# A change to a kernel

A Trainium2 kernel in Tile. Each change is traced through the code before it is run; then its result is given, and at the end why.

## The reference

~~~python
import numpy as np
import jax
import jax.numpy as jnp
def _softmax(x, axis=-1):
    return jax.nn.softmax(x, axis=axis)
def _gelu(x):
    return jax.nn.gelu(x, approximate=True)
def _silu(x):
    return jax.nn.silu(x)
def _sigmoid(x):
    return jax.nn.sigmoid(x)
def _layernorm(x, axis=-1, eps=1e-5):
    m = jnp.mean(x, axis=axis, keepdims=True)
    v = jnp.var(x, axis=axis, keepdims=True)
    return (x - m) / jnp.sqrt(v + eps)
def _scatter_add(tgt, idx, src, axis=0):
    return tgt.at[idx].add(src)
def _segment_sum(src, seg, n):
    return jax.ops.segment_sum(src, seg, n)
kernel_name = 'mk_adj_resnorm_d1_adj_256_13a3ee'
def setup_inputs(seed: int = 0):
    np.random.seed(seed)
    _w = jnp.asarray
    def _rec_inputs():
        import jax
        import jax.numpy as jnp
        _gk = jax.random.key(seed)
        x = 7.22e-05 + 1 * jax.random.normal(jax.random.fold_in(_gk, 1), (8, 4096, 256), jnp.float32)
        _w = (1.0 + jnp.arange(4096, dtype=jnp.float32)) ** -0.5
        _w = _w / _w.mean()
        _pij = jnp.clip(0.00195312 * _w[:, None] * _w[None, :], 0.0, 1.0)
        _a = jax.random.uniform(jax.random.fold_in(_gk, 2), (4096, 4096)) < _pij
        _a = jnp.logical_or(_a, jnp.swapaxes(_a, -1, -2))
        _a = jnp.logical_or(_a, jnp.eye(4096, dtype=bool))
        _af = _a.astype(jnp.float32)
        _af = _af * jax.random.uniform(jax.random.fold_in(_gk, 3), (4096, 4096), jnp.float32, 0.05, 0.119748)
        adj = _af
        return x, adj
    x, adj = _rec_inputs()
    def _L0_gnn_setup():
        import jax, jax.numpy as jnp
        import numpy as np
        B, N, F_IN, F_OUT = (8, 4096, 256, 256)
        key = jax.random.key(seed)
        k1, k2, k3 = jax.random.split(key, 3)
        H = jax.random.normal(k1, (B, N, F_IN), dtype=jnp.float32)
        W = jax.random.normal(k2, (F_IN, F_OUT), dtype=jnp.float32) * (1.0 / np.sqrt(F_IN))
        A = jax.random.normal(k3, (N, N), dtype=jnp.float32) * (1.414 * np.sqrt(2.0 / (N + N)))
        return {'H': H, 'W': W, 'A': A}
    _L0_gnn_all = _L0_gnn_setup()
    _L0_gnn_in = {k: v for k, v in _L0_gnn_all.items() if k in ('W', )}
    del _L0_gnn_all
    return {
        "x": x,
        "adj": adj,
        "L0_gnn_W": _L0_gnn_in["W"],
    }
def reference(x, adj, L0_gnn_W):
    import jax
    import jax.numpy as jnp
    def _L0_gnn_ref(H, W, A):
        import jax, jax.numpy as jnp
        import numpy as np
        B, N, F_IN, F_OUT = (8, 4096, 256, 256)
        HW = jnp.einsum('bnf,fo->bno', H, W)
        A_norm = jax.nn.relu((A + A.T) * 0.5)
        D = jnp.sum(A_norm, axis=1)
        D_safe = jnp.where(D > 0, D, 1.0)
        d_inv_sqrt = jnp.where(D > 0, D_safe ** (-0.5), 0.0)
        DAD = d_inv_sqrt[:, None] * A_norm * d_inv_sqrt[None, :]
        L_norm = jnp.eye(N, dtype=H.dtype) - DAD
        out = jnp.einsum('nm,bmo->bno', L_norm, HW)
        return jax.nn.relu(out)
    x = _layernorm(x + _L0_gnn_ref(x, L0_gnn_W, adj), axis=-1)
    return x
~~~

## The kernel

This version passes the check below. Parts that the changes do not touch are left out, as marked.

~~~python
from contextlib import ExitStack, nullcontext
import numpy as np
import concourse.bass as bass
import concourse.tile as tile
from concourse import mybir
from concourse.masks import make_identity
from concourse._compat import with_exitstack
F32 = mybir.dt.float32
AF = mybir.ActivationFunctionType
ALU = mybir.AluOpType
AX = mybir.AxisListType
BF16 = mybir.dt.bfloat16
I32 = mybir.dt.int32
U32 = mybir.dt.uint32
U8 = mybir.dt.uint8
UNITS = [
    (
        [(6, 6), (4, 14), (4, 28), (4, 20), (2, 34), (2, 12), (0, 0), (2, 4)],
        [(66, 2, 42), (204, 2, 24), (131, 2, 38), (37, 2, 40), (14, 2, 26), (13, 2, 0), (107, 2, 18), (30, 2, 32), (151, 2, 2)],
        (2, 36),
        [
            [(-1, 0, 0, 4)],
# ... lines 23 to 353 left out
SEQ = [*range(1, 10), 0, *range(10, 16)]
HUBS = [2] * 16
# ... lines 356 to 363 left out
):
    nc = tc.nc
    B, N, F = x.shape
    FO = w.shape[1]
    P = 128
    S = 512
    A = S // P
    NS = N // S
    NB = N // P
    FC = F // P
    G = B * FO
    NU = NB // 2
    Q = 64
    E = 32
    QU = P // E
    NE = 2 * QU
    HOLD = 10
    RING = 12
    TAIL = 4
    EPS = 1e-5
    FIRST = NE + 7
    NM = max(FIRST, *(len(kinds) for _, kinds, *_ in UNITS))
    NC = G // S
    M1 = NB + 1
    L = P // 2
    T = 2
    BLOCKS = [[1, NB - 2], *([T * u, T * u + 1] for u in range(1, NU - 1)), [NB - 1]]
    ALONE = 3
    def blocks(u):
        return len(BLOCKS[u])
    def woven(w):
        return 0 < w < NB // T - 1
    def rows_of(ap, m, bs=slice(None)):
        if not woven(m // T):
            return ap[bs, m * P : (m + 1) * P, :].rearrange("b p f -> p b f")
        return pair_of(ap, m // T, bs)[:, :, m % T, :]
    def pair_of(ap, w, bs):
        return ap[bs, w * T * P : (w + 1) * T * P, :].rearrange("b (p t) f -> p b t f", t=T)
    def firsts(u):
        return min(len(UNITS[u][1]), FIRST - NE)
    def groups(mask):
        return [g for g in range(NE) if mask >> g & 1]
    def halves_of(u):
        singles, kinds, (n, first), *_ = UNITS[u]
        runs = [(1 << g, n, at) for g, (n, at) in enumerate(singles)] + kinds
        runs.append(((1 << QU * blocks(u)) - 1, n, first))
        at = {k + i: mask for mask, n, k in runs for i in range(n)}
        assert sorted(at) == list(range(len(at))) and len(at) == sum(n for _, n, _ in runs)
        return [(at[2 * t], at.get(2 * t + 1, 0)) for t in range((len(at) + 1) // 2)]
    halves = [halves_of(u) for u in range(NU)]
    tiles = [len(h) for h in halves]
    def owner(u, t):
        top, bottom = halves[u][t]
        if top & (top - 1) == 0 and bottom & (bottom - 1) == 0:
            return ALONE
        m = top | bottom
        return 2 if m & 15 and m >> QU else int(m >> QU > 0)
    tmax = max(tiles)
    const = ctx.enter_context(tc.tile_pool(name="const", bufs=1))
    dram = ctx.enter_context(tc.tile_pool(name="dram", bufs=1, space=bass.MemoryType.DRAM))
    ident = const.tile([P, P], F32, name="ident")
    make_identity(nc, ident)
    w_sb = const.tile([P, FC, FO], F32, name="w_sb")
    nc.scalar.dma_start(w_sb, w.rearrange("(c p) o -> p c o", p=P))
    uses = const.tile([P, NB, N // E], U8, name="uses")
    part = const.tile([P, NB, NS], F32, name="part")
    neg_half = const.tile([P, NB], F32, name="neg_half")
    nc.vector.memset(neg_half, -0.5)
    e = const.tile([P, NB], F32, name="e")
    r = const.tile([P, NB], F32, name="r")
    minus_r = const.tile([P, NB], F32, name="minus_r")
    a_dram = dram.tile([NS * N + 1, S], F32, name="a_dram")
    g_dram = dram.tile([N + 1, G], F32, name="g_dram")
    psum = ctx.enter_context(tc.tile_pool(name="psum", bufs=4, space=bass.MemoryType.PSUM))
    ipool = ctx.enter_context(tc.tile_pool(name="ipool", bufs=2))
    zero = ipool.tile([NB, P], F32, tag="wide_0", name="zero", bufs=1)
# ... lines 440 to 442 left out
    def region(i, j):
        return a_dram[(i * NS + j) * S : (i * NS + j + 1) * S, :].rearrange("(p a) s -> p a s", a=A)
    lower = const.tile([P, P], BF16, name="lower")
    ones = const.tile([P, P], BF16, name="ones")
# ... lines 447 to 450 left out
    iota_q = const.tile([P, P], BF16, name="iota_q")
# ... lines 452 to 454 left out
    iota_p = const.tile([P, 1], F32, name="iota_p")
# ... lines 456 to 458 left out
    jval = const.tile([P, NB], F32, name="jval")
# ... lines 460 to 462 left out
    carry = const.tile([P, NM, M1], BF16, name="carry")
    nc.vector.memset(carry, 1.0)
    nc.vector.memset(carry[:, :, 0:1], 0.0)
    NT = NE + NM
# ... lines 467 to 476 left out
    def start_of(u, g, size):
        m = BLOCKS[u][g // QU]
        return (m // A * S * S + m % A * P + g % QU * E * (size == E)) // size
# ... lines 480 to 499 left out
    tables = const.tile([P, ends[-1]], I32, name="tables")
# ... lines 501 to 509 left out
    own = const.tile([P, NE, 2], F32, name="own")
# ... lines 511 to 514 left out
    over = const.tile([P, NU], F32, name="over")
    kinds_in = [const.tile([P, NM, M1], BF16, name=f"kinds_in_{n}") for n in range(2)]
    ahead_of = [const.tile([P, NM, M1], BF16, name=f"ahead_of_{n}") for n in range(2)]
    for n in range(2):
        nc.vector.memset(kinds_in[n][:, :, 0:1], 0.0)
    plan = {}
    def wide(k, name):
        return ipool.tile([P, NM, NB], F32, tag=name, name=f"{name}_{k}", bufs=1)
    def match(n, u, pat, k, masks, by):
        full = [P, k, NB]
        f = wide(f"{u}_{n}", "wide_0")[:, :k]
        beside = wide(f"{u}_{n}", "wide_1")[:, :k].bitcast(I32)
        nc.vector.tensor_tensor(
            beside, pat.unsqueeze(1).to_broadcast(full), masks.unsqueeze(2).to_broadcast(full), ALU.bitwise_and
# ... lines 529 to 532 left out
        best = ipool.tile([P, NB], F32, tag="best", name=f"best_{u}_{n}", bufs=1)
        nc.vector.tensor_reduce(best, f.rearrange("p k m -> p m k"), AX.X, ALU.max)
        nc.vector.tensor_scalar(best, best, 0.5, None, ALU.max)
        nc.vector.tensor_tensor(
            kinds_in[n][:, :k, 1:], f, best.unsqueeze(1).to_broadcast(full), ALU.is_equal
# ... lines 538 to 547 left out
    def patterns(u):
        def t(shape, name, dtype=F32, **kw):
            return ipool.tile(shape, dtype, tag=name, name=f"{name}_{u}", **kw)
        def weave(out, pairs_of, by):
            nc.vector.scalar_tensor_tensor(out, pairs_of[:, :, 1], by, pairs_of[:, :, 0], ALU.mult, ALU.add)
        used = wide(f"used_{u}", "wide_0").rearrange("p k m -> p (k m)")[:, : NE * NB]
        used = used.rearrange("p (s m) -> p s m", m=NB)
        nb = blocks(u)
# ... lines 556 to 563 left out
        for n, b in spans:
            diag = used[:, :, BLOCKS[u][b] : BLOCKS[u][b] + n]
            nc.vector.tensor_tensor(diag, diag, own[:, :, b : b + n], ALU.max)
        if HUBS[u]:
            nc.vector.memset(used[:, :, : HUBS[u]], 0.0)
        halved = wide(f"two_{u}", "wide_1")
        two = halved[:, :QU]
        weave(two, used.rearrange("p (b h) m -> p b h m", h=2), 2.0)
# ... lines 572 to 580 left out
        match(0, u, code, k, beyond[:, u, :k], weight[:, NM - k :])
        plan[u] = pat, code
    def ranks(n, k, q):
        nc.tensor.matmul(
            q, lhsT=ones, rhs=ahead_of[n][:, :k], start=True, stop=False, skip_group_check=True
        )
        nc.tensor.matmul(
            q[:, :, :NB],
            lhsT=lower,
            rhs=kinds_in[n][:, :k, 1:],
            start=False,
            stop=True,
            skip_group_check=True,
        )
    def count(u, q):
        k = NE + firsts(u)
        ranks(0, k, q[:, : k * M1].rearrange("p (k m) -> p k m", m=M1))
    def place(u, q):
        pat, code = plan[u]
        n = firsts(u)
        k, kk = NE + n, len(UNITS[u][1])
        q = q[:, : k * M1].rearrange("p (k m) -> p k m", m=M1)
        full = [P, k, NB]
        fits, at = wide(f"fits_{u}", "wide_0")[:, :k], wide(f"at_{u}", "wide_1")[:, :k]
        nc.vector.tensor_tensor(
            fits, q[:, :, :NB], limit[:, u, :k].unsqueeze(2).to_broadcast(full), ALU.is_le
# ... lines 607 to 610 left out
        def small(name):
            return ipool.tile([P, NM], F32, tag=name, name=f"{name}_{u}", bufs=1)
        left, begin = small("left"), small("begin")
        if n:
            nc.vector.tensor_tensor(begin[:, :n], q[:, NE:, NB], limit[:, u, NE:k], ALU.min)
        yield
        nc.vector.tensor_tensor(fits, fits, kinds_in[0][:, :k, 1:], ALU.mult)
        nc.vector.tensor_tensor(at, at, fits, ALU.mult)
        slot = ipool.tile([P, NB], F32, tag="slot", name=f"slot_{u}", bufs=3)
        nc.vector.tensor_reduce(slot, at.rearrange("p k m -> p m k"), AX.X, ALU.add)
        if n:
            nc.vector.tensor_sub(left[:, :n], limit[:, u, NE:k], begin[:, :n])
            nc.vector.tensor_add(begin[:, :n], begin[:, :n], base[:, u, NE:k])
        if kk > n:
            nc.vector.tensor_copy(left[:, n:kk], limit[:, u, k : NE + kk])
            nc.vector.tensor_copy(begin[:, n:kk], base[:, u, k : NE + kk])
        by = ipool.tile([P, NM], F32, tag="by", name=f"by_{u}", bufs=1)
        if kk:
            nc.vector.scalar_tensor_tensor(by[:, :kk], left[:, :kk], 0.0, weight[:, NM - kk :], ALU.is_gt, ALU.mult)
        yield
        taken = ipool.tile([P, NB], F32, tag="none", name=f"taken_{u}", bufs=1)
        nc.vector.tensor_scalar(taken, slot, 0.0, 512.0, ALU.is_gt, ALU.mult)
        open_ = ipool.tile([P, NB], I32, tag="open", name=f"open_{u}", bufs=1)
        nc.vector.tensor_add(open_, taken, code)
        match(1, u, open_, kk, beyond[:, u, NE : NE + kk], by[:, :kk])
        plan[u] = pat, slot, left, begin
    def count_more(u, q):
        k = len(UNITS[u][1])
        ranks(1, k, q[:, : k * M1].rearrange("p (k m) -> p k m", m=M1))
    def place_more(u, q):
        pat, slot, left, begin = plan[u]
        k = len(UNITS[u][1])
        q = q[:, : k * M1].rearrange("p (k m) -> p k m", m=M1)[:, :, :NB]
        full = [P, k, NB]
        fits, at = wide(f"fits2_{u}", "wide_0")[:, :k], wide(f"at2_{u}", "wide_1")[:, :k]
        nc.vector.tensor_tensor(fits, q, left[:, :k].unsqueeze(2).to_broadcast(full), ALU.is_le)
        nc.vector.tensor_tensor(at, q, begin[:, :k].unsqueeze(2).to_broadcast(full), ALU.add)
        nc.vector.tensor_tensor(fits, fits, kinds_in[1][:, :k, 1:], ALU.mult)
        nc.vector.tensor_tensor(at, at, fits, ALU.mult)
        more = ipool.tile([P, NB], F32, tag="best", name=f"more_{u}", bufs=1)
        nc.vector.tensor_reduce(more, at.rearrange("p k m -> p m k"), AX.X, ALU.add)
        nc.vector.tensor_add(slot, slot, more)
        none = ipool.tile([P, NB], F32, tag="none", name=f"none2_{u}", bufs=1)
        nc.vector.tensor_scalar(none, slot, 0.0, None, ALU.is_equal)
        rest = ipool.tile([P, M1], BF16, tag="rest", name=f"rest_{u}", bufs=2)
        nc.vector.memset(rest[:, 0:1], 0.0)
        nc.vector.scalar_tensor_tensor(rest[:, 1:], pat, 0.0, none, ALU.is_gt, ALU.mult)
        before = ipool.tile([P, M1], BF16, tag="before", name=f"before_{u}", bufs=2)
        nc.vector.tensor_tensor_scan(before, carry[:, 0], rest, 0.0, ALU.mult, ALU.add)
        plan[u] = slot, rest, before
        yield
    def count_rest(u, q):
        _, rest, before = plan[u]
        nc.tensor.matmul(q, lhsT=ones, rhs=before, start=True, stop=False, skip_group_check=True)
        nc.tensor.matmul(
            q[:, :NB], lhsT=lower, rhs=rest[:, 1:], start=False, stop=True, skip_group_check=True
        )
    def place_rest(u, q):
        slot, rest, _ = plan[u]
        room, first = (n * L for n in UNITS[u][2])
        nc.vector.tensor_scalar(over[:, u : u + 1], q[:, NB : NB + 1], float(room), None, ALU.is_gt)
        fits = ipool.tile([P, NB], F32, tag="best", name=f"fits1_{u}", bufs=1)
        nc.vector.scalar_tensor_tensor(fits, q[:, :NB], float(room), rest[:, 1:], ALU.is_le, ALU.mult)
        pos = ipool.tile([P, NB], F32, tag="pos1", name=f"pos1_{u}", bufs=1)
        nc.vector.scalar_tensor_tensor(pos, q[:, :NB], float(first), fits, ALU.add, ALU.mult)
        yield
        nc.vector.tensor_add(slot, slot, pos)
        ip = ipool.tile([P, NB], I32, tag="open", name=f"ip_{u}", bufs=1)
        nc.vector.tensor_scalar(ip, slot, -1.0, None, ALU.add)
        digit = ipool.tile([P, NB], I32, tag="digit", name=f"digit_{u}", bufs=1)
        at = ipool.tile([P, 2, NB], F32, tag="at", name=f"at_{u}", bufs=3)
        nc.vector.tensor_single_scalar(digit, ip, 7, ALU.arith_shift_right)
        nc.vector.tensor_copy(at[:, 0], digit)
        nc.vector.tensor_single_scalar(digit, ip, P - 1, ALU.bitwise_and)
        nc.vector.tensor_copy(at[:, 1], digit)
        plan[u] = at
    def spread(u, hot, val):
        at, n = plan[u], tiles[u]
        plan[u] = hot, val
        for m in range(0, NB, NB // 4):
            ms = slice(m, m + NB // 4)
            nc.vector.tensor_tensor(
                hot[:, ms],
                iota_q.unsqueeze(1).to_broadcast([P, NB // 4, P]),
                at[:, 1, ms].unsqueeze(2).to_broadcast([P, NB // 4, P]),
                ALU.is_equal,
            )
            if m % (NB // 2):
                yield
        inn = val[:, :, 1, :n]
        nc.vector.tensor_tensor(
            inn,
            iota_q[:, :n].unsqueeze(1).to_broadcast([P, NB, n]),
            at[:, 0, :].unsqueeze(2).to_broadcast([P, NB, n]),
            ALU.is_equal,
        )
        yield
        nc.vector.tensor_tensor(
            val[:, :, 0, :n], inn, jval.unsqueeze(2).to_broadcast([P, NB, n]), ALU.mult
        )
        yield
        nc.vector.tensor_scalar(inn, inn, iota_p, None, ALU.mult)
    def collect(u, pl):
        hot, val = plan[u]
        for m in range(NB):
            nc.tensor.matmul(
                pl,
                lhsT=hot[:, m],
                rhs=val[:, m, :, : tiles[u]],
                start=(m == 0),
                stop=(m == NB - 1),
                skip_group_check=True,
            )
            yield
    def index(u, pl):
        t = tiles[u]
        def small(name, dtype=F32, bufs=1):
            return ipool.tile([P, tmax], dtype, tag=name, name=f"{name}_{u}", bufs=bufs)[:, :t]
        low, gi = small("low"), small("gi", U32, 3)
        nc.vector.tensor_scalar(low, pl[:, 1, :], float(N), None, ALU.add)
        nc.vector.scalar_tensor_tensor(gi, pl[:, 0, :], float(P), low, ALU.mult, ALU.add)
        four, at, ai = small("four", I32), small("row"), small("ai", U32, 3)
        nc.vector.tensor_copy(four, pl[:, 0, :])
        nc.vector.tensor_single_scalar(four, four, 2, ALU.arith_shift_right)
        nc.vector.tensor_copy(at, four)
        nc.vector.scalar_tensor_tensor(at, at, float(NS * S - A), pl[:, 0, :], ALU.mult, ALU.add)
        nc.vector.scalar_tensor_tensor(at, pl[:, 1, :], float(A), at, ALU.mult, ALU.add)
        ts = slice(tiles_at[u], tiles_at[u] + t)
        nc.vector.scalar_tensor_tensor(low, at, 0.0, offset_of[:, ts], ALU.is_lt, ALU.mult)
        nc.vector.tensor_scalar(at, at, float(NS * N), None, ALU.add)
        if u == 0:
            other = ipool.tile([P, t], U32, tag="other", name="other", bufs=1)
            step = start_of(0, QU, P) - start_of(0, 0, P)
            also = small("also")
            nc.vector.tensor_scalar(also, at, float(NS * N), float(step), ALU.is_lt, ALU.mult)
            nc.vector.tensor_tensor(also, also, low, ALU.add)
            nc.vector.scalar_tensor_tensor(other, at, float(S // P), also, ALU.mult, ALU.add)
        nc.vector.tensor_tensor(at, at, scale_of[:, ts], ALU.mult)
        nc.vector.tensor_tensor(ai, at, low, ALU.add)
        plan[u] = (gi, ai, other) if u == 0 else (gi, ai)
    def run(steps):
        for _ in steps:
            pass
    with (
        tc.tile_pool(name="adj", bufs=4) as blocks_pool,
        tc.tile_pool(name="sym", bufs=3) as spool,
        tc.tile_pool(name="xin", bufs=2) as xpool,
        tc.tile_pool(name="stat1", bufs=2) as stat1,
        ExitStack() as holds,
    ):
        hpool = {
            m: holds.enter_context(tc.tile_pool(name=f"hold_{m}", bufs=1)) for m in range(NB - HOLD, NB)
        }
        strips = holds.enter_context(tc.tile_pool(name="strips", bufs=10))
        def load_adj(i, j):
            t = blocks_pool.tile([P, A, S], F32, tag="adj", name=f"adj_{i}_{j}")
            for w in range(A // T):
                lo = i * S + w * T * P
                order = "(p t) s -> p t s" if woven(lo // (T * P)) else "(t p) s -> p t s"
                nc.sync.dma_start(
                    t[:, w * T : (w + 1) * T], adj[lo : lo + T * P, j * S : (j + 1) * S].rearrange(order, t=T)
                )
            return t
        def columns(j, a):
            lo = a // T * T * P
            return slice(lo + a % T, lo + T * P, T) if woven((j * A + a) // T) else slice(a * P, (a + 1) * P)
        def symmetrise(i, j, tij, tji, sym):
            for a in range(A):
                pt = psum.tile([P, S], F32, tag="b0", name=f"tr_{i}_{j}_{a}")
                for c in range(A):
                    ins = nc.tensor.transpose(pt[:, c * P : (c + 1) * P], tji[:, c, columns(i, a)], ident)
                done_pe.append(ins.ins)
                ways = [woven(j * A // T + w) for w in range(A // T)]
                runs = [(0, S, ways[0])] if ways[0] == ways[1] else [(w * T * P, (w + 1) * T * P, ways[w]) for w in range(2)]
                for lo, hi, way in runs:
                    new, old, out_ = pt[:, lo:hi], tij[:, a, lo:hi], sym[:, a, lo:hi]
                    if way:
                        old = old.rearrange("p (w k t) -> p w t k", t=T, k=P)
                        new, out_ = (v.rearrange("p (w t k) -> p w t k", t=T, k=P) for v in (new, out_))
                    nc.vector.tensor_add(out_, new, old)
                yield
        def keep(i, j, sym, diag):
            nc.scalar.activation(sym, sym, AF.Relu, scale=0.5)
            rows = slice(i * A, (i + 1) * A)
            sums = stat1.tile([P, A, S // E], F32, tag="sums", name=f"sums_{i}_{j}", bufs=3)
            nc.vector.tensor_reduce(sums, sym.rearrange("p a (c q) -> p a c q", q=E), AX.X, ALU.add)
            ins = nc.gpsimd.tensor_scalar(
                uses[:, rows, j * S // E : (j + 1) * S // E], sums, 0.0, None, ALU.is_gt
            )
            flags.append(ins.ins)
            nc.vector.tensor_reduce(part[:, rows, j], sums, AX.X, ALU.add)
            nc.scalar.dma_start(region(i, j), sym)
            if i == j:
                for a in range(A):
                    nc.gpsimd.tensor_copy(diag[:, a, :], sym[:, a, a * P : (a + 1) * P])
        def degrees(i):
            ms = slice(i * A, (i + 1) * A)
            deg = stat1.tile([P, A], F32, tag="deg", name=f"deg_{i}")
            none = stat1.tile([P, A], F32, tag="none", name=f"none_{i}")
            nc.vector.tensor_reduce(deg, part[:, ms, :], AX.X, ALU.add)
            nc.vector.tensor_scalar(none, deg, 0.0, None, ALU.is_le)
            nc.vector.tensor_add(e[:, ms], deg, none)
            nc.gpsimd.tensor_tensor(r[:, ms], e[:, ms], neg_half[:, :A], ALU.pow)
            nc.vector.tensor_scalar(minus_r[:, ms], r[:, ms], -1.0, None, ALU.mult)
        def lower_diagonal(i, diag):
            ms = slice(i * A, (i + 1) * A)
            minus_e = stat1.tile([P, A], F32, tag="minus_e", name=f"minus_e_{i}")
            nc.vector.tensor_scalar(minus_e, e[:, ms], -1.0, None, ALU.mult)
            for a in range(A):
                nc.vector.scalar_tensor_tensor(
                    diag[:, a, :], ident, minus_e[:, a : a + 1], diag[:, a, :], ALU.mult, ALU.add
                )
                nc.gpsimd.dma_start(region(i, i)[:, a, a * P : (a + 1) * P], diag[:, a, :])
        held = {}
        lead = [psum.tile([P, S], F32, tag="b1", name=f"lead_{c}") for c in range(G // S)]
        done = []
        done_pe = []
        waiting = []
        loads = []
        def load(t, source):
            with tc.issue_after(loads[-1]) if loads else nullcontext():
                loads.append(nc.gpsimd.dma_start(t, source).ins)
        def fetch(m):
            t = strips.tile([P, P], F32, tag="strip", name=f"strip_{m}")
            load(t, region(m // A, 0)[:, m % A, :P])
            return t
        def multiply(m, g, strip):
            for c in range(G // S):
                nc.tensor.matmul(
                    lead[c],
                    lhsT=strip,
                    rhs=g[:, c * S : (c + 1) * S],
                    start=not done,
                    stop=len(done) == NB - 1,
                    skip_group_check=True,
                )
                yield
            done.append(m)
        def form(m, known, alone=False):
            H = B // 2
            xin = []
            for h in range(2):
                t = xpool.tile([P, H, F], F32, tag="xin", name=f"xin_{m}_{h}", bufs=3)
# ... lines 854 to 856 left out
                else:
                    nc.sync.dma_start(t, source)
                xin.append(t)
            xt = xpool.tile([P, B, FC, P], F32, tag="xt", name=f"xt_{m}", bufs=1)
            for b in range(0, B, 2):
                pt = psum.tile([P, 2, FC, P], F32, tag="b0", name=f"xtr_{m}_{b}")
# ... lines 863 to 867 left out
            if known:
                g = xpool.tile([P, G], F32, tag="g", name=f"gt_{m}")
            else:
                g = hpool[m].tile([P, G], F32, name=f"held_{m}")
            for b in range(0, B, 2):
                pg = psum.tile([P, 2 * FO], F32, tag="b0", name=f"pg_{m}_{b}")
                for k in range(2):
                    for c in range(FC):
# ... lines 876 to 881 left out
                        )
                done_pe.append(ins.ins)
                to = g[:, b * FO : (b + 2) * FO]
                if known:
# ... lines 886 to 889 left out
            if known:
                nc.scalar.dma_start(g_dram[m * P : (m + 1) * P, :], g)
                waiting.append((m, g, fetch(m)))
            else:
                held[m] = g
        def release(m):
            g = held.pop(m)
            if m % 2:
                nc.vector.tensor_scalar(g, g, r[:, m : m + 1], None, ALU.mult)
            else:
                nc.scalar.mul(g, g, r[:, m : m + 1])
            nc.scalar.dma_start(g_dram[m * P : (m + 1) * P, :], g)
            waiting.append((m, g, fetch(m)))
        diags = {}
        def release_all(i):
            for m in range(i * A, (i + 1) * A):
                if m in held:
                    release(m)
            lower_diagonal(i, diags.pop(i))
        known, early = [], list(range(NB - HOLD, NB))
        def quota(i, j):
            if i in (2, 3) and j == i:
                return 0
            return int(j > i or i > 3)
        due = []
        def run_due(flush=False):
            for d in due:
                d[0] -= 1
            while due and (flush or due[0][0] <= 0):
                _, fn, args = due.pop(0)
                fn(*args)
        begun_lists = {}
        def more(u):
            next(begun_lists[u], None)
        def bank(u, name):
            return psum.tile([P, NM * M1], F32, tag="b0", name=f"{name}_{u}")
        def count_place(u):
            q = bank(u, "q0")
            count(u, q)
            begun_lists[u] = place(u, q)
            more(u)
        def count_place_more(u):
            q = bank(u, "q1")
            count_more(u, q)
            begun_lists[u] = place_more(u, q)
            more(u)
        def count_place_rest(u):
            q = bank(u, "q2")
            count_rest(u, q[:, :M1])
            run(place_rest(u, q[:, :M1]))
        def collect_index(u):
            pl = psum.tile([P, 2, tiles[u]], F32, tag="b0", name=f"pl_{u}")
            run(collect(u, pl))
            index(u, pl)
        def begun_spread(u):
            hot = spool.tile([P, A, S], F32, tag="sym", name=f"hot_{u}")
            mixed = blocks_pool.tile([P, A, S], F32, tag="adj", name=f"mixed_{u}")
            n = NB * P
            yield from spread(
                u,
                hot.rearrange("p a s -> p (a s)")[:, : n // 2].bitcast(BF16).rearrange("p (m q) -> p m q", q=P),
                mixed.rearrange("p a s -> p (a s)")[:, : NB * tmax].bitcast(BF16).rearrange("p (m k t) -> p m k t", k=2, t=tmax),
            )
        for _ in form(early.pop(0), False):
            pass
        for i in range(NS):
            diag = stat1.tile([P, A, P], F32, tag="diag", name=f"diag_{i}")
            for j in range(i, NS):
# ... lines 958 to 960 left out
                parts = [(p, spool.tile([P, A, S], F32, tag="sym", name=f"sym_{p[0]}_{p[1]}")) for p in parts]
# ... lines 962 to 964 left out
                for _ in range(quota(i, j)):
                    if known:
                        beside.append(form(known.pop(0), True, i >= 4))
                    elif early:
                        beside.append(form(early.pop(0), False))
                for n, (p, sym) in enumerate(parts):
                    for _ in symmetrise(*p, sym):
# ... lines 972 to 995 left out
            if i == 1:
# ... lines 997 to 1001 left out
                for u, at in (first, 15), (second_, 28):
                    pieces = begun_spread(u)
                    due += [[at + k, next, (pieces, None)] for k in range(5)]
                    due.append([at + 5, collect_index, (u,)])
            due.sort(key=lambda d: d[0])
        run_due(True)
# ... lines 1008 to 1013 left out
    def evict(i, py, ypool):
        y = ypool.tile([P, B, FO], F32, tag="y", name=f"y_{i}", bufs=1)
        for c in range(G // S):
            nc.scalar.activation(
                y.rearrange("p b o -> p (b o)")[:, c * S : (c + 1) * S],
                py[c],
                AF.Relu,
                scale=minus_r[:, i : i + 1],
            )
        return y
    def moments(i, y, z, stat):
        nc.vector.tensor_add(z, z, y)
        return statistics(i, z, stat)
    def statistics(i, z, stat, tag=""):
        n = z.shape[1]
        stats = stat.tile([P, n, 6], F32, tag=f"stats{n}", name=f"stats_{i}{tag}")
        mv = stat.tile([P, n, 2], F32, tag=f"mv{n}", name=f"mv_{i}{tag}")
        rstd = stat.tile([P, n], F32, tag=f"rstd{n}", name=f"rstd_{i}{tag}")
        for b in range(n):
            nc.vector.bn_stats(stats[:, b, :], z[:, b, :])
        for b in range(n):
            nc.vector.bn_aggr(mv[:, b, :], stats[:, b, :])
        nc.vector.tensor_scalar(rstd, mv[:, :, 1], EPS, None, ALU.add)
        return mv, rstd
    def inverse_root(i, v, stat):
        n = v.shape[1]
        half = stat.tile([P, n], F32, tag="half", name=f"half_{i}")
        bits = stat.tile([P, n], I32, tag="bits", name=f"bits_{i}")
        root = stat.tile([P, n], F32, tag="root", name=f"root_{i}")
# ... lines 1043 to 1045 left out
        for _ in range(3):
# ... lines 1047 to 1050 left out
    def normalise(i, z, mv, rstd):
        for b in range(B):
            nc.vector.tensor_scalar(
                z[:, b, :],
                z[:, b, :],
                mv[:, b, 0:1],
                rstd[:, b : b + 1],
                ALU.subtract,
                ALU.mult,
            )
# ... lines 1061 to 1063 left out
    def steps_of(u):
        steps = [[(t, None, b, j, n) for t, b, j, n in step] for step in UNITS[u][3]]
        todo = [(t, g) for t, (top, bottom) in enumerate(halves[u]) for g in groups(top | bottom)]
        cells = [(t, b * QU + e) for step in steps for t, _, b, j, n in step for e in range(j, j + n) if t >= 0]
        assert sorted(todo) == sorted(cells)
        assert all(len({j for _, _, _, j, _ in step}) == len(step) for step in steps)
        return steps
    with (
        tc.tile_pool(name="res_0", bufs=1) as res_0,
        tc.tile_pool(name="res_1", bufs=1) as res_1,
        tc.tile_pool(name="ypool", bufs=2) as ypool,
        tc.tile_pool(name="rows", bufs=1) as apool,
        ExitStack() as gath,
    ):
        res = [
            pool.tile([P, T * B * F], F32, name=f"res{n}") for n, pool in enumerate((res_0, res_1))
        ]
        hubs = [
            gath.enter_context(tc.tile_pool(name=f"hub_{h}", bufs=1)).tile([P, G], F32, name=f"g_hub{h}")
            for h in range(max(HUBS))
        ]
        ring = [
            gath.enter_context(tc.tile_pool(name=f"gath_{k}", bufs=1)).tile([P, G], F32, name=f"g{k}")
            for k in range(RING)
        ]
        ring_rows = [apool.tile([P, 2 * P], F32, tag=f"a{k}", name=f"ga{k}") for k in range(RING)]
        hub_rows = [
            [apool.tile([P, 2 * P], F32, tag=f"h{h}{n}", name=f"gh{h}_{n}") for n in range(2)] for h in range(max(HUBS))
        ]
        lpool = gath.enter_context(tc.tile_pool(name="spread", bufs=1))
        stat = gath.enter_context(tc.tile_pool(name="stat", bufs=3))
# ... lines 1095 to 1108 left out
        def queue(engine):
            traced = reversed(nc.cur_bb.bb.instructions)
            return tc.issue_after(next(i for i in traced if i.engine == engines[engine]))
        def load_hub_rows(u):
            for h in range(HUBS[u]):
                at = hub_rows[h][SEQ.index(u) % 2]
                n = blocks(u) if u else 1
                for b in range(0, blocks(u), n):
                    m = BLOCKS[u][b]
                    cols = slice(m % A * P, (m % A + n) * P)
                    with queue("pool"):
                        nc.gpsimd.dma_start(at[:, b * P : (b + n) * P], region(h // A, m // A)[:, h % A, cols])
                got[u, -1 - h] = (at, hubs[h], 2)
        def gather(u, t, k):
            who = owner(u, t)
            at, gt = ring_rows[k], ring[k]
            gi, *ais = plan[u]
            parts = [(a_views[who], ais[0], at[:, : a_views[who].shape[1]])]
            if u == 0 and who == 2:
# ... lines 1128 to 1148 left out
        def gather_ahead():
            nonlocal asked
            while free and asked < len(order):
                gather(*order[asked], free.pop(0))
                asked += 1
            if asked == len(order) and not drained:
                drained.append(True)
                with queue("pool"):
                    nc.gpsimd.drain()
        later = []
        def after(n, fn, *args):
            later.append((n, fn, args))
        def run_later(by):
            ready = [l for l in later if l[0] <= by]
            later[:] = [(n - by, fn, args) for n, fn, args in later if n > by]
            for _, fn, args in ready:
                fn(*args)
        H = B // 2
        xr = {}
        def views(u, tile_of):
            if u is not None and woven(u):
                z = tile_of.rearrange("p (b t f) -> p b t f", b=B, t=T)
                return [z[:, :, t, :] for t in range(T)]
            z = tile_of.rearrange("p (t b f) -> p t b f", b=B, t=T)
            return [z[:, t] for t in range(T)]
        def ask_rows(u, n, engine):
            tile_of = res[(SEQ.index(u) + 1) % 2]
            for b, m in enumerate(BLOCKS[u]):
                xr[m] = views(u, tile_of)[b]
            if woven(u):
                bs = slice(n * H, (n + 1) * H)
                engine.dma_start(tile_of.rearrange("p (b t f) -> p b t f", b=B, t=T)[:, bs], pair_of(x, u, bs))
            elif n < blocks(u):
                m = BLOCKS[u][n]
                engine.dma_start(xr[m], rows_of(x, m))
        xr[0] = views(None, res[0])[0]
        nc.sync.dma_start(xr[0], rows_of(x, 0))
        for n in range(2):
            ask_rows(SEQ[0], n, nc.sync)
        for h in range(max(HUBS)):
            with queue("pool"):
                nc.gpsimd.dma_start(hubs[h], g_dram[h * P : (h + 1) * P, :])
# ... lines 1191 to 1195 left out
        py = {0: lead}
        gather_ahead()
        left = {}
        def finish_last(i):
            z, banks = xr.pop(i), py.pop(i)
            y = ypool.tile([P, B, FO], F32, tag="y", name=f"y_{i}", bufs=1)
            n = S // FO
            parts = [slice(c * n, (c + 1) * n) for c in range(G // S)]
            for c, bs in enumerate(parts):
                with queue("act"):
                    nc.scalar.activation(
                        y[:, bs].rearrange("p b o -> p (b o)"),
                        banks[c],
                        AF.Relu,
                        scale=minus_r[:, i : i + 1],
                    )
            with queue("pool"):
                nc.gpsimd.tensor_add(z[:, parts[0]], z[:, parts[0]], y[:, parts[0]])
            with queue("dve"):
                nc.vector.tensor_add(z[:, parts[1]], z[:, parts[1]], y[:, parts[1]])
            stats = []
            for c in range(len(parts) + 1):
                if c < len(parts):
                    if c == 2:
                        with queue("dve"):
                            nc.vector.tensor_add(z[:, parts[3]], z[:, parts[3]], y[:, parts[3]])
                    with queue("dve"):
                        mv, rstd = statistics(i, z[:, parts[c]], stat, f"_{c}")
                    if c == 0:
                        with queue("pool"):
                            nc.gpsimd.tensor_add(z[:, parts[2]], z[:, parts[2]], y[:, parts[2]])
                    with queue("pool"):
                        nc.gpsimd.tensor_tensor(rstd, rstd, neg_half[:, :n], ALU.pow)
                    stats.append((mv, rstd))
                if c == 0:
                    continue
                bs, (mv, rstd) = parts[c - 1], stats[c - 1]
                shift = stat.tile([P, n], F32, tag="shift", name=f"shift_{c - 1}")
                with queue("dve"):
                    nc.vector.scalar_tensor_tensor(shift, mv[:, :, 0], -1.0, rstd, ALU.mult, ALU.mult)
                for b in range(n):
                    nc.scalar.activation(
                        y[:, bs.start + b, :],
                        z[:, bs.start + b, :],
                        AF.Identity,
                        bias=shift[:, b : b + 1],
                        scale=rstd[:, b : b + 1],
                    )
                engine = nc.sync if c < len(parts) else nc.scalar
                engine.dma_start(rows_of(out, i, bs), y[:, bs])
        def finish(i):
            if i == NB - 1:
                while later:
                    run_later(1)
                while finished:
                    put()
                finish_last(i)
                return
            with queue("act"):
                y = evict(i, py.pop(i), ypool)
            def rest():
                z = xr.pop(i)
                with queue("dve"):
                    mv, var = moments(i, y, z, stat)
                with queue("dve"):
                    rstd = inverse_root(i, var, stat)
                in_turn(normalise, i, z, mv, rstd)
                w = i // T
                if not woven(w):
                    finished.append((rows_of(out, i), z))
                elif i % T:
                    whole = res[(SEQ.index(w) + 1) % 2].rearrange("p (b t f) -> p b t f", b=B, t=T)
                    for n in range(2):
                        bs = slice(n * H, (n + 1) * H)
                        finished.append((pair_of(out, w, bs), whole[:, bs]))
            after(2, rest)
        def put():
            if finished:
                to, z = finished.pop(0)
                with queue("sp"):
                    nc.sync.dma_start(to, z)
        def ask(u, n):
            with queue("act"):
                ask_rows(u, n, nc.scalar)
        ahead = {u: {k: SEQ[n + k] for k in (1, 2, 3, 4, 5) if n + k < NU} for n, u in enumerate(SEQ)}
        def prepare(u):
            if 2 in ahead[u]:
                v = ahead[u][2]
                in_turn(
                    run,
                    spread(
                        v,
                        lpool.tile([P, NB, P], BF16, tag="hot", name=f"hot_{v}", bufs=1),
                        lpool.tile([P, NB, 2, tmax], BF16, tag="val", name=f"val_{v}", bufs=1),
                    ),
                )
        def classify(u):
            if 5 in ahead[u]:
                in_turn(patterns, ahead[u][5])
        threads = []
        def lists(u, room):
            q0, q1, pr, pl = (psum.tile([P, S], F32, tag="b0", name=f"lists{k}_{u}") for k in range(4))
            pr = pr[:, :M1]
            reads = []
            with queue("pe"):
                if 3 in ahead[u]:
                    count_rest(ahead[u][3], pr)
                    reads.append(place_rest(ahead[u][3], pr))
                if 4 in ahead[u]:
                    count_more(ahead[u][4], q1)
                    reads.append(place_more(ahead[u][4], q1))
                if 5 in ahead[u]:
                    count(ahead[u][5], q0)
                    reads.append(place(ahead[u][5], q0))
            in_turn(lambda: [next(steps, None) for steps in reads])
            if 2 in ahead[u]:
                v = ahead[u][2]
                pl = pl[:, : 2 * tiles[v]].rearrange("p (k t) -> p k t", k=2)
                threads.append((collect(v, pl), -(-NB // room)))
            def read():
                thread(NB)
                if 2 in ahead[u]:
                    in_turn(index, v, pl)
                for steps in reads:
                    in_turn(run, steps)
            after(2 * max(1, room - 1), read)
        def thread(n=0):
            for steps, pace in threads:
                for _ in range(n or pace):
                    with queue("pe"):
                        next(steps, None)
            if n:
                threads.clear()
        def in_turn(fn, *args):
            with queue("dve"):
                fn(*args)
        finished = []
        finish(0)
        def product(u, op, c, first, last):
            t, h, b, j, w = op
            at, gt, who = got[u, t]
            rows = slice(0, P) if h is None else slice(h * L, (h + 1) * L)
            cols = slice(j * E, (j + w) * E)
            off = -cols.start if who == ALONE else b * P if who == 2 else 0
            with queue("pe"):
                return nc.tensor.matmul(
                    py[BLOCKS[u][b]][c][cols, :],
                    lhsT=at[rows, off + cols.start : off + cols.stop],
                    rhs=gt[rows, c * S : (c + 1) * S],
                    start=first,
                    stop=last,
                    skip_group_check=True,
                )
        flip = 0
        for q, (u, step) in enumerate(steps):
            new = q == 0 or steps[q - 1][0] != u
            if new:
                prepare(u)
                if 1 in ahead[u]:
                    load_hub_rows(ahead[u][1])
                after(4, classify, u)
                if q == 0:
                    after(8, put)
                else:
                    after(2, ask, u, 0)
                    after(6, ask, u, 1)
                    after(8, put)
                    after(12, put)
                left, begun = {}, set()
                for v, st in steps[q:]:
                    if v == u:
                        for _, _, b, j, w in st:
                            for e in range(j, j + w):
                                left[b, e] = left.get((b, e), 0) + 1
                for m in BLOCKS[u]:
                    py[m] = []
            touched = sorted({op[2] for op in step})
            for b in touched:
                if not py[BLOCKS[u][b]]:
                    py[BLOCKS[u][b]] = [
                        psum.tile([P, S], F32, tag=f"b{b}", name=f"py_{u}_{b}_{c}") for c in range(NC)
                    ]
            cells_of = {op: {(op[2], e) for e in range(op[3], op[3] + op[4])} for op in step}
            opens = {op: not cells & begun for op, cells in cells_of.items()}
            for op, cells in cells_of.items():
                for cell in cells:
                    left[cell] -= 1
                assert not opens[op] or op[4] == QU
                begun |= cells
            last = {op: not any(left[cell] for cell in cells) for op, cells in cells_of.items()}
            tiled = step[0][1] is not None
            turns = []
            for n in range(NC):
                for k, op in enumerate(step):
                    c = (n + (flip ^ op[1]) * NC // 2) % NC if tiled else n
                    if tiled and n >= NC // 2 and k == 0:
                        with queue("pe"):
                            turn = nc.tensor.nop()
                        tc.add_manual_dep(
                            turn.ins,
                            turns[n - NC // 2].ins.name,
                            mybir.DependencyInfo(mybir.DependencyClass.Sync, mybir.DependencyReason.DATA),
                            reason="the halves of the array change banks",
                        )
                    ins = product(u, op, c, opens[op], last[op])
                turns.append(ins)
            flip ^= tiled
            for t in dict.fromkeys(op[0] for op in step):
                uses_left[u, t] -= sum(op[0] == t for op in step)
                if t >= 0 and not uses_left[u, t]:
                    free.append(slot_of[u, t])
            gather_ahead()
            run_later(2)
            thread()
            for b in touched:
                if not any(left[b, e] for e in range(QU)):
                    if b == 0:
                        room = sum(v == u for v, _ in steps[q + 1 :]) - 1
                        after(2, lists, u, max(room, 1))
                    finish(BLOCKS[u][b])
        while later:
            run_later(1)
        while finished:
            put()
    anyf = ipool.tile([P, 1], F32, tag="anyf", name="anyf")
    nc.vector.tensor_reduce(anyf, over, AX.X, ALU.max)
    anyi = ipool.tile([P, 1], I32, tag="anyi", name="anyi")
    nc.vector.tensor_copy(anyi, anyf)
    short = nc.values_load(anyi[0:1, 0:1], min_val=0, max_val=1)
    with tc.If(short > 0):
        with (
            tc.tile_pool(name="full", bufs=2) as full,
            tc.tile_pool(name="ypool3", bufs=2) as ypool,
            tc.tile_pool(name="stat3", bufs=3) as stat,
        ):
            for i in range(NB):
                lt = full.tile([P, NB, P], F32, tag="l", name=f"l_{i}", bufs=2)
                for k in range(NS):
                    nc.sync.dma_start(
                        lt[:, k * A : (k + 1) * A], region(k, i // A)[:, :, i % A * P : (i % A + 1) * P]
                    )
                py = [psum.tile([P, S], F32, tag="b0", name=f"pz_{i}_{c}") for c in range(G // S)]
                for m in range(NB):
                    gt = full.tile([P, G], F32, tag="g", name=f"gf_{i}_{m}", bufs=4)
# ... lines 1440 to 1449 left out
                z = full.tile([P, B, F], F32, tag="z", name=f"z_{i}")
# ... lines 1451 to 1454 left out
_INS = ["x", "adj", "L0_gnn_W"]
_OUTS = [((8, 4096, 256), "float32")]
def kernel(**inputs):
# ... lines 1458 to 1464 left out
    for name in _INS:
        a = _np.ascontiguousarray(inputs[name])
        arrays[f"in_{name}_dram"] = a
        args.append(nc.dram_tensor(f"in_{name}_dram", a.shape, _mybir.dt.from_np(a.dtype), kind="ExternalInput").ap())
    for i, (shape, dtype) in enumerate(_OUTS):
        dt = _mybir.dt.from_np(_np.dtype(dtype))
        args.append(nc.dram_tensor(f"out_{i}_dram", shape, dt, kind="ExternalOutput").ap())
# ... lines 1472 to 1477 left out
~~~

## The check

Each version is built for the chip and then run in the instruction-level simulator with its race detector on. The run must end, and the outputs must be finite and agree with the reference within bounds. A version can fail by a data race, a semaphore race, a deadlock, NaN or inf, wrong values, a read of memory that it has not written, or a refusal by the build. The simulator fills memory that was never written with NaN and refuses most reads of bytes that still belong to an earlier tile. Tile gives a tile its slot at its first write; tiles of one tag take their slots in the order in which the code first writes them, while other ready work may be reordered; a deadlock over slots is found when the kernel is built.

## Change 1, to the kernel above

~~~diff
--- before.py
+++ after.py
@@ -726,6 +726,10 @@
         t = tiles[u]
         def small(name, dtype=F32, bufs=1):
             return ipool.tile([P, tmax], dtype, tag=name, name=f"{name}_{u}", bufs=bufs)[:, :t]
+        hot, _ = plan[u]
+        counts = hot[:, :2].bitcast(F32)[:, :, :t]
+        nc.vector.tensor_copy(counts, pl)
+        pl = counts
         low, gi = small("low"), small("gi", U32, 3)
         nc.vector.tensor_scalar(low, pl[:, 1, :], float(N), None, ALU.add)
         nc.vector.scalar_tensor_tensor(gi, pl[:, 0, :], float(P), low, ALU.mult, ALU.add)
@@ -1311,14 +1315,14 @@
             if 2 in ahead[u]:
                 v = ahead[u][2]
                 pl = pl[:, : 2 * tiles[v]].rearrange("p (k t) -> p k t", k=2)
-                threads.append((collect(v, pl), -(-NB // room)))
+                threads.append((collect(v, pl), -(-NB // max(1, room - 1))))
             def read():
                 thread(NB)
                 if 2 in ahead[u]:
                     in_turn(index, v, pl)
                 for steps in reads:
                     in_turn(run, steps)
-            after(2 * max(1, room - 1), read)
+            after(2 * max(1, room - 2), read)
         def thread(n=0):
             for steps, pace in threads:
                 for _ in range(n or pace):
~~~

### Trace

1. Hunks. (a) `index` takes `hot, _ = plan[u]`, views `hot[:, :2].bitcast(F32)[:, :, :t]`, copies PSUM `pl` there and rebinds `pl`. Touched: the hot tile (tag `hot`, or a `sym` slot) and the `b0` bank of `pl`. (b) The collect pace divides by `max(1, room - 1)`. (c) `read` is queued at `2 * max(1, room - 2)`. No new tile, tag or pool.

2. Is `plan[u]` a pair `(hot, val)` when `index` runs? `spread` does `at, n = plan[u], tiles[u]` and then `plan[u] = hot, val`. `collect` unpacks the same pair and stores nothing. `index` overwrites it only on its last line. In the first phase, `collect_index` runs `run(collect(u, pl))` and then `index`, after the five `next` steps of `begun_spread`. In the second phase `prepare` runs all of `spread` for `ahead[u][2]`, and `read` calls `index` for that v. The name is bound on both paths.

3. Does the view hold t columns? `hot` is [128, 32, 128] BF16, so `hot[:, :2]` is [128, 2, 128] BF16, 256 bytes per row, and as F32 it is [128, 2, 64]. A t above 64 would not fit. Unit 0 has 6+4+4+4+2+2+0+2 = 24 halves from singles, 18 from nine kinds and 2 more: 44 halves, 22 tiles. For the others, `mixed` has A*S = 2048 F32 columns, of which `[:, : NB * tmax]` must give 32*tmax before the rearrange with `t=tmax`; hence tmax is at most 64. The destination shape [128, 2, t] equals that of `pl`, and the address starts on a multiple of 4.

4. Is the copy overwriting weights still being read? `collect` issues 32 matmuls with `lhsT=hot[:, m]`; m = 0 and m = 1 read the overwritten bytes. The copy also reads `pl`, whose accumulation stops at m = 31, and in code order it follows all 32: `run(collect...)` in one path, `thread(NB)` in the other. Tile records both the read-after-write on `pl` and the write-after-read on `hot`, so the DVE copy waits for PE. The Trainium skill's TensorE page says matmuls complete in program order, so the wait on the last covers m = 0 and 1.

5. Could `hot` have lost its slot? Tag `hot` has `bufs=1`, and the next first write is in the next unit's `prepare`. Let block 0 finish at step s with room = 5: six steps remain. `lists` runs at s+1; `read` was due at s+1+4 and now at s+1+3, while the next unit begins at s+7. With room = 1 or 2 both versions give one step. So `read` is never later than before, and the old `read` already ended with hot's matmul reads. In the `sym` pool, `index` follows directly on `collect`, inside the pool's block. No slot of tag `hot` is held across a later first write of that tag.

6. Do all 32 partial sums still arrive? Room = 5: `thread()` runs at s+1, s+2, s+3 with pace 8, giving 24; `read` at s+4 calls `thread(NB)`, which issues the remaining 8 and lets exhausted generators return None. Room = 1: pace 32, done in one call. Room = 2: pace 32 as well. No matmul is lost, and `threads.clear()` comes after.

7. Does the earlier `read` reach something unready? It also finishes `place_rest`, `place_more` and `place`, whose first parts ran in `lists`, after their counts. `place_more` still precedes `place` in `reads`, so `kinds_in[1]` is consumed before `match(1, ...)` rewrites it. `gi` and `ai` have three slots: writing unit n+2 retires n-1, whose gathers are all traced before unit n. `match`, `gather` and `place` are partly left out; their place in the order is what counts here. The `b0` bank of `pl` is freed sooner.

8. Are the operands legal and exact? The copy has a single PSUM input and an F32 SBUF output. The following ops read two SBUF operands starting at partition 0, so the different-quadrant hazard on the VectorE page does not arise. That page also warns that DVE order alone does not make a same-engine read safe; the copy followed by `tensor_scalar(low, pl[:, 1, :], ...)` is a tracked dependency on one tile, so Tile supplies the wait. F32 to F32 keeps the integers unchanged. The scribbled `hot` rows are fully rewritten by the next `spread`.

9. Weighing: no fault was found. The riskiest access is the DVE write into `hot[:, :2]` over matmul weights, closed by `thread(NB)` ahead of `in_turn(index, v, pl)` and Tile's tracked dependency. A remaining doubt is the widening bitcast of a three-dimensional BF16 slice, where the inner run is contiguous and even. The forecast is a pass.

Verdict before the run: it passes the check (chance of passing: 87 in 100).

### Result

The version passed the check. It also gave the right result on a Trainium2 chip.

## Why change 1 passed

A near version deadlocked:

~~~text
DeadlockException: Deadlock detected!
Tile wide_0_counts_3_5752 (needed by I-5753, InstTensorCopy from kernel.py::731) is waiting for a slot of tag 'wide_0' of pool 'ipool' (bufs=1); all of that tag's slots are held by wide_0_fits_6_5619.
Tile py_2_0_3_5863 (needed by I-5867, InstMatmult from kernel.py::1345) is waiting for a slot of tag 'b0' of pool 'psum' (bufs=4); all of that tag's slots are held by lists3_1_5591, py_2_0_0_5860, py_2_0_1_5861, py_2_0_2_5862.
If the tiles on a line above must be live at the same time, raise bufs= for their tag or give some of them another tag.
  line 1476, in kernel: with _tile.TileContext(nc) as tc:
~~~

From that version to this one:

~~~diff
--- before.py
+++ after.py
@@ -727,6 +727,6 @@
         def small(name, dtype=F32, bufs=1):
             return ipool.tile([P, tmax], dtype, tag=name, name=f"{name}_{u}", bufs=bufs)[:, :t]
-        counts = wide(f"counts_{u}", "wide_0").rearrange("p k m -> p (k m)")[:, : 2 * t]
-        counts = counts.rearrange("p (k t) -> p k t", k=2)
+        hot, _ = plan[u]
+        counts = hot[:, :2].bitcast(F32)[:, :, :t]
         nc.vector.tensor_copy(counts, pl)
         pl = counts
~~~

The easiest place to break was where the copied counts live. `lists` runs the first part of `place` for unit 6, which writes `fits` in tag `wide_0` (`bufs=1`) and yields. The tile is still needed by `nc.vector.tensor_tensor(fits, fits, kinds_in[0][:, :k, 1:], ALU.mult)`. In `read`, `in_turn(index, v, pl)` comes before `in_turn(run, steps)`, and `in_turn` queues each behind the last DVE instruction.

The near version made `index` ask for `wide(f"counts_{u}", "wide_0")`. Its message names that cycle: `wide_0_counts_3_5752` waits for the slot held by `wide_0_fits_6_5619`, whose last uses are traced after the copy. The second line is likely a consequence: `lists3_1_5591` is the `pl` that the blocked copy must read, so `py_2_0_3_5863` finds all four `b0` slots held.

Here `counts = hot[:, :2].bitcast(F32)[:, :, :t]` takes bytes of a tile that already has a slot, so no slot is requested. Those bytes are dead weights: `thread(NB)` traces the remaining matmuls first, and Tile orders the write behind them. The deciding slot rule comes from the check's text and the message.

The trace in hindsight. The forecast was right. Steps 4 and 5 decided it; step 1 notes that no new tile, tag or pool is added. Step 5 is false in "the old `read` already ended with hot's matmul reads": at room = 1 the pace is 32, so `thread()` at s+1 issues all 32 matmuls and the old `read` at s+2 has none left. There `index` newly extends the life of `hot` by a step. That is safe only if the next `prepare` comes later, which needs at least two steps left; `max(room, 1)` also admits fewer, and most step lists in UNITS are not printed. The pass settles that for these units, and the widening bitcast left open in step 9. The other numbers recount: 44 halves, 22 tiles, 24 + 8 matmuls.

To carry over. When a change adds a scratch buffer to code that runs between two parts of a generator, check whether the tag's only slot is held by a tile the later part still uses. When it reuses a dead tile's bytes instead, check that the last reader is traced before the write and the slot's next owner after the last use.
